# A change to a kernel

A Trainium2 kernel in raw Bass. Each change is traced through the code before it is run; then its result is given, and at the end why.

## The inputs

The reference program's inputs, by name, type and shape:

~~~text
x: float32 [4, 2048, 512]
ctx_768: float32 [4, 77, 384]
L0_xattn_W_text: float32 [512, 512]
L0_xattn_b_text: float32 [512]
L0_xattn_W_audio: float32 [384, 512]
L0_xattn_b_audio: float32 [512]
L0_xattn_W_out: float32 [512, 512]
L0_xattn_b_out: float32 [512]
L0_xattn_g1: float32 [512]
L0_xattn_beta1: float32 [512]
L0_xattn_g2: float32 [512]
L0_xattn_beta2: float32 [512]
L0_xattn_g_out: float32 [512]
L0_xattn_beta_out: float32 [512]
~~~

## The kernel

This version passes the check below. Parts that the changes do not touch are left out, as marked.

~~~python
from contextlib import ExitStack
import concourse.bass as bass
from concourse import mybir
F32 = mybir.dt.float32
F32R = mybir.dt.float32r
ALU = mybir.AluOpType
ACT = mybir.ActivationFunctionType
AX_X = mybir.AxisListType.X
P = 128
EPS = 1e-5
def cross_attention(nc, x, ctx, w_text, b_text, w_audio, b_audio, w_out, b_out,
                    g1, beta1, g2, beta2, g_out, beta_out, out):
    B, L, D = x.shape
    _, S, DA = ctx.shape
    H = w_text.shape[1]
    KD, KA, KH = D // P, DA // P, H // P
# ... lines 17 to 20 left out
    STEPS = B * L // ROWS
    PER_BATCH = L // ROWS
    BS = B * S
    KEYS = [(at, min(P, BS - at)) for at in range(0, BS, P)]
    SW = S + 3
    SC = S + 2
    NX = S + 1
    X_AT, X_ROW = 16, D + 96
    SC_AT = X_AT + D + 1
    HALF = SW + D // 2
# ... lines 31 to 40 stand in the diff
            return stack.enter_context(nc.sbuf_tensor(name, shape, dt))
        def sem(name):
            return stack.enter_context(nc.semaphore(name))
        psT = stack.enter_context(nc.psum_tensor("psT", [P, 512], F32))
        psY = stack.enter_context(nc.psum_tensor("psY", [P, T, 1024], F32))
        psE = stack.enter_context(nc.psum_tensor("psE", [P, 512], F32))
        psO = stack.enter_context(nc.psum_tensor("psO", [P, 512], F32))
        psD = stack.enter_context(nc.psum_tensor("psD", [P, 512], F32))
        B_BANK = (psY[:, 0, 0:512], psY[:, 1, 0:512])
        A_BANK = (psY[:, 0, 512:1024], psY[:, 1, 512:1024])
        ident = sb("ident", [P, P])
        proj = sb("proj", [P, B, KD, ROW_W], F32R)
# ... lines 53 to 55 left out
        score_d = psD[:, 0:BS].rearrange("p (b s) -> p b s", b=B)
        floor = psD[:, BS:BS + 2 * T]
# ... lines 58 to 62 left out
        x_hi = sb("x_hi", [P, 2, T, D], F32R)
# ... lines 64 to 73 left out
        prob = psD[:, BS + 2 * T:BS + 2 * T + T * S].rearrange("p (t s) -> p t s", t=T)
# ... lines 75 to 85 left out
        VECS = (g1, g2, beta2, b_audio, beta1, b_text)
        vec_rows = sb("vec_rows", [len(VECS) * KH, P])
        vec_cols = sb("vec_cols", [P, len(VECS) * KH])
        g1s = vec_cols[:, 0:KH]
        bt_rows = sb("bt_rows", [P, H])
        bo_rows = sb("bo_rows", [P, H])
        mask = sb("mask", [P, P])
        half = sb("half", [P, KD])
        gram_diag = sb("gram_diag", [P, KD])
# ... lines 95 to 101 stand in the diff
        pick = sb("pick", [4, 2, P], F32R)
        sums = sb("sums", [P, 16])
        vmean = sb("vmean", [P, 2, len(KEYS)])
        lin = sb("lin", [P, KD])
        wa = sb("wa", [P, KA, H])
        cxT = sb("cxT", [P, KA, BS])
        vT = sb("vT", [P, KH, BS])
        vT_hi = sb("vT_hi", [P, KH, BS], F32R)
        vT_lo = sb("vT_lo", [P, KH, BS], F32R)
# ... lines 111 to 132 left out
        ones_r, diag_hi, diag_lo = kg_lo[:, 0, 0:P], kg_lo[:, 1, :], kg_lo[:, 2, :]
        kT_hi, kT_lo = vT_hi, vT_lo
        assert len(KEYS) <= KA
        vb_hi = wa[:, 0:len(KEYS), :].bitcast(F32R)
        wt = xs_rows[:, 0:2, :, X_AT:X_AT + D].rearrange("p b t d -> p (b t) d")
        wo = xs_rows[:, 2:4, :, X_AT:X_AT + D].rearrange("p b t d -> p (b t) d")
        assert KH * D == B * H
        assert KH == B
        spare_hi = x_hi[:, 1].rearrange("p t d -> p (t d)")
# ... lines 142 to 148 stand in the diff
        wo_loaded = [sem(f"wo_loaded{n}") for n in range(2)]
        ctx_loaded, vec_loaded = sem("ctx_loaded"), sem("vec_loaded")
        bt_loaded, bo_loaded = sem("bt_loaded"), sem("bo_loaded")
        gs_loaded, t_copied = sem("gs_loaded"), sem("t_copied")
        mean_r_ready = sem("mean_r_ready")
        ident_ready, ones_ready, gain_ready = sem("ident_ready"), sem("ones_ready"), sem("gain_ready")
        cxT_psum, cxT_ready = sem("cxT_psum"), sem("cxT_ready")
        vec_psum, vec_ready = sem("vec_psum"), sem("vec_ready")
        vT_psum, vT_ready, vT_hi_ready, vT_lo_ready = sem("vT_psum"), sem("vT_ready"), sem("vT_hi_ready"), sem("vT_lo_ready")
# ... lines 158 to 173 left out
        extras_ready, lin_hi_ready, lin_lo_ready = sem("extras_ready"), sem("lin_hi_ready"), sem("lin_lo_ready")
        gram_sq_ready, gram_dot_ready, kept_ready, left_ready, root_ready = sem("gram_sq_ready"), sem("gram_dot_ready"), sem("kept_ready"), sem("left_ready"), sem("root_ready")
        root_cols_ready, root_psum, root_rows_ready = sem("root_cols_ready"), sem("root_psum"), sem("root_rows_ready")
        upper_ready, mask_ready, turned_psum = sem("upper_ready"), sem("mask_ready"), sem("turned_psum")
        turned_ready, gram_ready = sem("turned_ready"), sem("gram_ready")
        dve_own, pool_own, act_own = sem("dve_own"), sem("pool_own"), sem("act_own")
        W_BANK = (psT[:], B_BANK[0], psD[:], psO[:])
        V_BANK = (A_BANK[0], A_BANK[1], B_BANK[1], psE[:])
        VAL_BANK = (psT[:], B_BANK[0], A_BANK[1])
        KSQ = (kSq0, A_BANK[1][:, 0:BS], B_BANK[1][:, 0:BS], psE[:, 0:BS])
# ... lines 184 to 190 stand in the diff
        projB_psum, proj_psum = sem("projB_psum"), sem("proj_psum")
        part_ready, sc_ready, quad_ready = sem("part_ready"), sem("sc_ready"), sem("quad_ready")
        stat_ready = sem("stat_ready")
        rstd_ready = sem("rstd_ready")
        logits_ready = sem("logits_ready")
        max_ready = sem("max_ready")
        prob_ready = sem("prob_ready")
        inv_ready, probT_psum = sem("inv_ready"), sem("probT_psum")
# ... lines 199 to 205 left out
        SUM_P = {(LAST - 1, 0): psO[:], (LAST - 1, 1): A_BANK[0], (LAST, 0): A_BANK[1], (LAST, 1): B_BANK[1]}
# ... lines 207 to 212 left out
        def segments(n):
            at, w = KEYS[n]
            for q in range(B):
                for high, dst, row, first, last in PLACES:
                    lo, hi = max(q * S + first, at), min(q * S + last, at + w)
# ... lines 218 to 240 left out
        def _(sp):
# ... lines 242 to 251 left out
            def copy_gram(k):
                sp.wait_ge(gram_ready, k + 1)
                one = f32(proj[:, 0:1, k, SW:SW + D])
                sp.dma_start(f32(proj[:, 1:B, k, SW:SW + D]), one.to_broadcast([P, B - 1, D])).then_inc(t_copied, 16)
            def body(b, i, live):
                if live(0):
# ... lines 258 to 281 left out
                if live(6):
# ... lines 283 to 312 left out
        def _(pool):
            nc.gpsimd.memset(ident[:], 1.0).then_inc(pool_own, 1)
# ... lines 315 to 318 left out
            nc.gpsimd.affine_select(out=ident[:], in_=ident[:], compare_op=ALU.is_equal, fill=0.0, base=0,
# ... lines 320 to 326 left out
            for k in range(KD):
                for at in (0, A_AT):
                    nc.gpsimd.memset(f32(proj[:, :, k, at:at + SW]), 0.0).then_inc(pool_own, 1)
# ... lines 330 to 332 left out
            nc.gpsimd.memset(f32(proj[:, :, :, NX_A:NX_A + 1]), -1.0 / D).then_inc(extras_ready, 1)
# ... lines 334 to 338 left out
            nc.gpsimd.tensor_tensor(root[:], gram_left[:], half[:], ALU.pow).then_inc(root_ready, 1)
            def out_lo(k):
                pool.wait_ge(wo_hi_ready, k + 1)
                nc.gpsimd.tensor_tensor(wo_lo[:, k, :], wo[:, k, :], f32(wo_hi[:, k, :]), ALU.subtract).then_inc(wo_ready, 1)
            for k in range(KH):
                out_lo(k)
            def triangle(k):
                pool.wait_ge(pool_own, 5 + 2 * KD)
                pool.wait_ge(g_lo, k + 1)
                nc.gpsimd.tensor_tensor(rest[k][:, 0:P], f32(rest[k][:, 0:P]), mask[:], ALU.mult).then_inc(mask_ready, 1)
                at = SW + k * P
                nc.gpsimd.tensor_tensor(upper[:, k, :], f32(proj[:, 0, k, at:at + P]), mask[:], ALU.mult).then_inc(upper_ready, 1)
            triangle(0)
            triangle(1)
            triangle(2)
            triangle(3)
            pool.wait_ge(kvar_ready, 1)
            nc.gpsimd.tensor_tensor(krstd[:, 0:3], kvar[:, 0:3], neg_half[:, 0:3], ALU.pow).then_inc(krstd_ready, 1)
            def every_batch(cols):
# ... lines 358 to 368 stand in the diff
                nc.gpsimd.tensor_tensor(proj[:, 0, k, at:at + P], f32(proj[:, 0, k, at:at + P]), f32(upper[:, k, :]), ALU.add).then_inc(gram_ready, 1)
            pool.wait_ge(gs_loaded, 32)
            nc.gpsimd.tensor_scalar(gain[:], gain[:], float(H) ** 0.5, 0.0, ALU.mult, ALU.add).then_inc(gain_ready, 1)
            pool.wait_ge(gain_ready, 1)
            def gain_of(b, i, t, lag):
                q = (b - lag) % B
                wait_if_positive(pool, z_ready, T, i, T * (b - lag) + t + 1)
                nc.gpsimd.tensor_tensor(zs[:, q, t, :], zs[:, q, t, :], gain[:], ALU.mult).then_inc(zg_ready, 1)
            def shift_of(b, i, t, lag):
                q = (b - lag) % B
                wait_if_positive(pool, zg_ready, T, i, T * (b - lag) + t + 1)
                nc.gpsimd.tensor_tensor(zs[:, q, t, :], zs[:, q, t, :], shift[:], ALU.add).then_inc(out_ready, 1)
            def body(b, i, live):
                if live(2) or live(4):
                    wait_if_positive(pool, stat_ready, 1, i, b - 1)
                    nc.gpsimd.tensor_tensor(rstd[:, b, :], stat_eps[:, b, :], neg_half[:], ALU.pow).then_inc(rstd_ready, 1)
                if live(4):
                    q = (b - 4) % B
                    wait_if_positive(pool, rstd_ready, 1, i, b - 1)
# ... lines 388 to 396 stand in the diff
                pool.wait_ge(stat_ready, n)
                nc.gpsimd.tensor_tensor(rstd[:, q, at:at + w], stat_eps[:, q, at:at + w], neg_half[:, 0:w], ALU.pow).then_inc(rstd_ready, 1)
            def mean_shift(n, j):
                pool.wait_ge(rstd_ready, n)
                nc.gpsimd.tensor_tensor(shift2[:, j % B, :], sc[:, j % B, :, NX], rstd[:, j % B, T:2 * T], ALU.mult).then_inc(shift2_ready, 1)
            def late_gain(j, t):
                pool.wait_ge(z_ready, T * j + t + 1)
                nc.gpsimd.tensor_tensor(zs[:, j % B, t, :], zs[:, j % B, t, :], gain[:], ALU.mult).then_inc(zg_ready, 1)
            def late_shift(j, t):
                pool.wait_ge(zg_ready, T * j + t + 1)
                nc.gpsimd.tensor_tensor(zs[:, j % B, t, :], zs[:, j % B, t, :], shift[:], ALU.add).then_inc(out_ready, 1)
# ... lines 408 to 424 left out
        def _(act):
# ... lines 426 to 429 left out
            def load_row(row, v, loaded):
                act.dma_start(row[:], v.rearrange("(a h) -> a h", a=1).to_broadcast([P, H])).then_inc(loaded, 16)
            def text_sum(n, k):
                act.wait_ge(wt_loaded[k], 16)
                act.wait_ge(act_own, n + 1)
                nc.scalar.activation(waste_act[:, 0, :], wt[:, k, :], ACT.Copy, scale=-1.0 / H,
# ... lines 436 to 441 left out
            nc.scalar.activation(mean_r, mean_of, ACT.Copy).then_inc(mean_r_ready, 1)
            act.wait_ge(ones_ready, 2)
            nc.scalar.activation(ones_r, ones, ACT.Copy).then_inc(mean_r_ready, 1)
            def out_hi(n):
                act.wait_ge(wo_loaded[n], 16)
                for k in (2 * n, 2 * n + 1):
                    nc.scalar.activation(wo_hi[:, k, :], wo[:, k, :], ACT.Copy).then_inc(wo_hi_ready, 1)
# ... lines 449 to 455 left out
            for k in range(KH):
                act.wait_ge(wtT_psum, k + 1)
                nc.scalar.activation(wtT_hi[:, k, :], W_BANK[k], ACT.Copy).then_inc(wtT_hi_ready, 1)
            for k in range(KA):
                act.wait_ge(cxT_psum, k + 1)
                nc.scalar.activation(cxT[:, k, :], V_BANK[k][:, 0:BS], ACT.Copy).then_inc(cxT_ready, 1)
            act.wait_ge(gram_sq_ready, 1)
            gram_square(KD - 1)
            def t_hi(k):
                act.wait_ge(g_psum, k + 1)
                nc.scalar.activation(proj[:, 0, k, SW + k * P:SW + D], W_BANK[k][:, 0:D - k * P], ACT.Copy, scale=2.0).then_inc(g_hi, 1)
            act.wait_ge(vec_ready, 1)
# ... lines 468 to 475 stand in the diff
            load_row(bo_rows, b_out, bo_loaded)
            load_row(gain, g_out, gs_loaded)
            load_row(shift, beta_out, gs_loaded)
            t_hi(0)
            t_hi(1)
            for k in range(KH):
                act.wait_ge(kc_ready, k + 1)
                act.wait_ge(vT_hi_ready, KH)
# ... lines 484 to 486 left out
            for k, bank in enumerate((0, 0, 1, 2)):
                act.wait_ge(turned_psum, bank + 1)
                act.wait_ge(upper_ready, k + 1)
                nc.scalar.activation(proj[:, 0, k, SW:SW + (k + 1) * P], TURNED[k], ACT.Copy).then_inc(turned_ready, 1)
# ... lines 491 to 494 left out
            for k in range(KH):
# ... lines 496 to 498 left out
                if k >= 1:
                    act.wait_ge(kT_ready, k)
                    nc.scalar.activation(kg_hi[:, k - 1, :], kT[:, k - 1, :], ACT.Copy, scale=g1s[:, k - 1:k]).then_inc(kg_hi_ready, 1)
            act.wait_ge(kT_ready, KH)
            nc.scalar.activation(kg_hi[:, KH - 1, :], kT[:, KH - 1, :], ACT.Copy, scale=g1s[:, KH - 1:KH]).then_inc(kg_hi_ready, 1)
            def hi_part(b, i, t):
                wait_if_positive(act, xT_psum, T, i, T * b + t + 1)
                wait_if_positive(act, proj_psum, T, i, T * (b - 2) + t + 1)
                nc.scalar.activation(x_hi[:, b % 2, t, :], psT[:], ACT.Copy).then_inc(x_hi_ready, 1)
            def score_hi(k):
                act.wait_ge(m_psum, k + 1)
                nc.scalar.activation(proj[:, :, k, SCORE_A:SCORE_A + S],
                                     M_BANK[k][:, 0:BS].rearrange("p (b s) -> p b s", b=B), ACT.Copy).then_inc(m_hi, 1)
            def keys_hi(k):
                act.wait_ge(kT_ready, k + 1)
                act.wait_ge(val_psum, len(KEYS))
                nc.scalar.activation(kT_hi[:, k, :], kT[:, k, :], ACT.Copy).then_inc(kT_hi_ready, 1)
# ... lines 516 to 526 left out
            nc.scalar.activation(cd_rows[:, 0, :], C_BANK[0:4, 0:BS], ACT.Copy).then_inc(cd_hi_ready, 1)
# ... lines 528 to 535 left out
            def normalise(b, i, t):
# ... lines 537 to 541 left out
                nc.scalar.activation(zs[:, q, t, :], hid[:, b % 2, t, :], ACT.Identity,
                                     bias=shift2[:, q, t:t + 1], scale=rstd[:, b, T + t:T + t + 1]).then_inc(z_ready, 1)
# ... lines 544 to 551 left out
            def prob_round(b, i):
                wait_if_positive(act, prob_ready, T, i, T * (b - 2) + T)
                wait_if_positive(act, probT_psum, 1, i, b - 2)
                nc.scalar.activation(parts[:, :, S_B:S_B + S], prob, ACT.Copy).then_inc(prob_hi_ready, 1)
            def parts_out(b, i):
                wait_if_positive(act, probT_psum, 1, i, b - 1)
                wait_if_positive(act, mix_psum, T, i, T * (b - 4) + T)
                nc.scalar.activation(parts_t[:, b % 2, :, :, :].rearrange("p t h r -> p (t h r)"), psE[:], ACT.Copy).then_inc(parts_t_ready, 1)
            def body(b, i, live):
                if live(0):
                    hi_part(b, i, 0)
                if live(3):
                    square(b, i, 0)
                if live(4):
                    normalise(b, i, 0)
                if live(2):
                    exponentials(b, i)
                    prob_round(b, i)
                if live(0):
                    hi_part(b, i, 1)
                if live(2):
                    parts_out(b, i)
                if live(3):
                    square(b, i, 1)
                if live(4):
                    normalise(b, i, 1)
            def params(where, row, freed, count, made):
                act.wait_ge(freed, count)
                nc.scalar.activation(where, row[:], ACT.Copy).then_inc(made, 1)
            written_out(body)
            END = STEPS // B
            def sum_weight(j, t):
                act.wait_ge(prob_ready, T * j + t + 1)
                nc.scalar.activation(weight(j, t), ident[:], ACT.Copy, scale=prob_sum[:, j % B, t:t + 1]).then_inc(weight_ready, 1)
# ... lines 586 to 591 left out
            def last_round(t):
                act.wait_ge(prob_ready, T * LAST + t + 1)
                act.wait_ge(probT_psum, LAST)
                nc.scalar.activation(parts[:, t, S_B:S_B + S], prob[:, t, :], ACT.Copy).then_inc(prob_hi_ready, 1)
            def last_parts_out(t):
                act.wait_ge(probT_psum, LAST + t + 1)
                act.wait_ge(mix_psum, T * (LAST - 1))
                nc.scalar.activation(parts_t[:, LAST % 2, t, :, :].rearrange("p h r -> p (h r)"),
                                     psE[:, 2 * t * P:2 * (t + 1) * P], ACT.Copy).then_inc(parts_t_ready, 1)
# ... lines 601 to 607 left out
            square(0, END, 0)
            normalise(0, END, 0)
            exponentials(0, END)
            prob_round(0, END)
            sum_weight(LAST - 1, 0)
            normalise(0, END, 1)
            parts_out(0, END)
            sum_weight(LAST - 1, 1)
            square(0, END, 1)
# ... lines 617 to 628 left out
            normalise(1, END, 0)
            sum_square(LAST, 1)
        @block.vector
        def _(dve):
# ... lines 633 to 637 left out
            def centre_text(n):
# ... lines 639 to 641 left out
                link(nc.vector.tensor_scalar(sums[:, k:k + 1], sums[:, 8 + k:9 + k], -1.0 / H, None, ALU.mult))
                nc.vector.tensor_scalar(wt[:, k, :], wt[:, k, :], sums[:, k:k + 1], None, ALU.add).then_inc(wc_ready, 1)
                dve.wait_ge(act_own, n + 2)
                nc.vector.tensor_scalar(wt[:, k + 1, :], wt[:, k + 1, :], sums[:, k + 1:k + 2], None, ALU.add).then_inc(wc_ready, 1)
# ... lines 646 to 649 left out
            for k in range(KH):
                dve.wait_ge(wtT_hi_ready, k + 1)
                nc.vector.tensor_tensor(wtT_lo[:, k, :], W_BANK[k], f32(wtT_hi[:, k, :]), ALU.subtract).then_inc(wtT_lo_ready, 1)
            for k in (1, 2):
                nc.vector.tensor_tensor_reduce(out=waste_dve[:, k, 0:H], in0=wt[:, k, :], in1=wt[:, k, :], scale=1.0, scalar=0.0,
                                               op0=ALU.mult, op1=ALU.add, accum_out=gram_diag[:, k:k + 1]).then_inc(gram_dot_ready, 1)
            dve.wait_ge(gram_sq_ready, 2)
            dve.wait_ge(gram_dot_ready, 2)
            nc.vector.tensor_scalar(gram_kept[:], gram_diag[:], KEPT, None, ALU.mult).then_inc(kept_ready, 1)
            dve.wait_ge(kept_ready, 1)
            nc.vector.tensor_tensor(gram_left[:], gram_diag[:], f32(gram_kept[:]), ALU.subtract).then_inc(left_ready, 1)
# ... lines 661 to 664 left out
            link(nc.vector.tensor_scalar(sums[:, 5:6], sums[:, 4:5], -1.0 / H, None, ALU.mult))
            nc.vector.tensor_scalar(bt_rows[:], bt_rows[:], sums[:, 5:6], None, ALU.add).then_inc(bc_ready, 1)
            def t_lo(k):
                dve.wait_ge(g_hi, k + 1)
                nc.vector.scalar_tensor_tensor(rest[k], W_BANK[k][:, 0:D - k * P], 2.0, f32(proj[:, 0, k, SW + k * P:SW + D]),
                                               ALU.mult, ALU.subtract).then_inc(g_lo, 1)
            dve.wait_ge(vec_ready, 1)
            nc.vector.scalar_tensor_tensor(cd_cols[:, :, 0], vec_cols[:, 5 * KH:6 * KH], sums[:, 5:6], g1s, ALU.add, ALU.mult).then_inc(cd_cols_ready, 1)
            nc.vector.tensor_scalar(cd_cols[:, :, 1], vec_cols[:, 4 * KH:5 * KH], SCALE, None, ALU.mult).then_inc(cd_cols_ready, 1)
            dve.wait_ge(cd_cols_ready, 2)
            nc.vector.tensor_copy(cd_parts[:, :, 0:2], cd_cols[:]).then_inc(cd_parts_ready, 1)
            dve.wait_ge(cd_parts_ready, 1)
            nc.vector.tensor_tensor(cd_parts[:, :, 2:4], cd_cols[:], f32(cd_parts[:, :, 0:2]), ALU.subtract).then_inc(cd_parts_ready, 1)
            def linear(k):
                nc.vector.tensor_tensor_reduce(out=waste_dve[:, k, 0:H], in0=wt[:, k, :], in1=bt_rows[:], scale=2.0, scalar=0.0,
                                               op0=ALU.mult, op1=ALU.add, accum_out=lin[:, k:k + 1]).then_inc(lin_ready, 1)
            def keys_lo(k):
# ... lines 682 to 693 stand in the diff
                keys_lo(k)
                if k < 2:
# ... lines 696 to 702 stand in the diff
            def lo_part(b, i, t):
                wait_if_positive(dve, x_hi_ready, T, i, T * b + t + 1)
                nc.vector.tensor_tensor(x_lo[:, b % 2, t, :], psT[:], f32(x_hi[:, b % 2, t, :]),
                                        ALU.subtract).then_inc(x_lo_ready, 1)
            dve.wait_ge(mean_psum, 1)
            for k in range(KH):
                nc.vector.tensor_tensor(kT[:, k, :], vT[:, k, :], A_BANK[0][:, 0:BS], ALU.subtract).then_inc(kc_ready, 1)
            for k in range(1, KH):
# ... lines 711 to 713 left out
                nc.vector.tensor_tensor(kSqSum, kSq0 if k == 1 else kSqSum, KSQ[k], ALU.add).then_inc(ksqsum_ready, 1)
# ... lines 715 to 718 left out
            for n, (at, w) in enumerate(KEYS):
                last = nc.vector.tensor_scalar(kvar[0:w, n:n + 1], A_BANK[1][0:w, n:n + 1], EPS, None, ALU.add)
            last.then_inc(kvar_ready, 1)
            linear(KD - 1)
            dve.wait_ge(krstd_ready, 1)
            for n, (at, w) in enumerate(KEYS):
                nc.vector.tensor_scalar(diag_hi[0:w, at:at + w], ident[0:w, 0:w], krstd[0:w, n:n + 1], None, ALU.mult).then_inc(diag_ready, 1)
            for n, (at, w) in enumerate(KEYS):
                dve.wait_ge(diag_ready, n + 1)
                nc.vector.scalar_tensor_tensor(diag_lo[0:w, at:at + w], ident[0:w, 0:w], krstd[0:w, n:n + 1],
                                               f32(diag_hi[0:w, at:at + w]), ALU.mult, ALU.subtract).then_inc(diag_ready, 1)
            def value(n):
                w = KEYS[n][1]
                dve.wait_ge(val_psum, n + 1)
                nc.vector.tensor_tensor_reduce(out=vbuf[0:w, n, :], in0=VAL_BANK[n][0:w, :], in1=bo_rows[0:w, :], scale=1.0, scalar=0.0,
                                               op0=ALU.add, op1=ALU.add, accum_out=vmean[0:w, 0, n:n + 1]).then_inc(val_ready, 1)
                dve.wait_ge(val_ready, n + 1)
                nc.vector.tensor_scalar(vmean[0:w, 1, n:n + 1], vmean[0:w, 0, n:n + 1], -1.0 / H, None, ALU.mult).then_inc(vmean_ready, 1)
            def value_lo(n):
                w = KEYS[n][1]
                dve.wait_ge(val_hi_ready, n + 1)
                nc.vector.scalar_tensor_tensor(vbuf[0:w, n, :].bitcast(F32R), vbuf[0:w, n, :], vmean[0:w, 1, n:n + 1],
                                               f32(vb_hi[0:w, n, :]), ALU.add, ALU.subtract).then_inc(val_lo_ready, 1)
# ... lines 742 to 744 left out
            for k in range(KH):
                nc.vector.scalar_tensor_tensor(kT[:, k, :], kT[:, k, :], vec_cols[:, KH + k:KH + k + 1], A_BANK[0][:, 0:BS],
                                               ALU.mult, ALU.mult).then_inc(kn_ready, 1)
            for k in range(KH):
                dve.wait_ge(kg_hi_ready, k + 1)
                nc.vector.scalar_tensor_tensor(kg_lo[:, k, :], kT[:, k, :], g1s[:, k:k + 1], f32(kg_hi[:, k, :]),
                                               ALU.mult, ALU.subtract).then_inc(kg_lo_ready, 1)
            def score_lo(k):
                dve.wait_ge(m_hi, k + 1)
                nc.vector.tensor_tensor(proj[:, :, k, SCORE_B:SCORE_B + S], M_BANK[k][:, 0:BS].rearrange("p (b s) -> p b s", b=B),
                                        f32(proj[:, :, k, SCORE_A:SCORE_A + S]), ALU.subtract).then_inc(m_lo, 1)
            def keys_rest(k):
                dve.wait_ge(kT_hi_ready, k + 1)
                nc.vector.tensor_tensor(kT_lo[:, k, :], kT[:, k, :], f32(kT_hi[:, k, :]), ALU.subtract).then_inc(kT_lo_ready, 1)
# ... lines 759 to 761 left out
            for n in range(2):
                nc.vector.tensor_tensor(pick[:, n, :], ident[0:4, n:n + 1].to_broadcast([4, P]),
                                        ident[0:4, n + 2:n + 3].to_broadcast([4, P]), ALU.add).then_inc(pick_ready, 1)
# ... lines 765 to 771 left out
            nc.vector.tensor_tensor(cd_rows[:, 1, :], C_BANK[0:4, 0:BS], f32(cd_rows[:, 0, :]), ALU.subtract).then_inc(cd_rows_ready, 1)
# ... lines 773 to 778 left out
            nc.vector.tensor_tensor_reduce(out=waste_dve[:, 0, 0:H], in0=bt_rows[:], in1=bt_rows[:], scale=1.0, scalar=0.0,
                                           op0=ALU.mult, op1=ALU.add, accum_out=sums[:, 6:7]).then_inc(dve_own, 1)
# ... lines 781 to 783 left out
            def part_of_scores(b, i, t):
                q = (b - 1) % B
                wait_if_positive(dve, projB_psum, T, i, T * (b - 1) + t + 1)
                nc.vector.tensor_tensor(sc_part[:, t, :], psY[:, t, B_AT:B_AT + SC], score_c[:, q, :], ALU.add).then_inc(part_ready, 1)
            def scores_and_quad(b, i, t):
# ... lines 789 to 791 left out
                at = 512 + ROOT_A - HALF
                nc.vector.tensor_tensor(sc[:, q, t, :], psY[:, t, at:at + SC], sc_part[:, t, :], ALU.add).then_inc(sc_ready, 1)
                wait_if_positive(dve, sc_ready, T, i, T * (b - 1) + t + 1)
                nc.vector.tensor_tensor_reduce(out=waste_dve[:, t, 0:QUAD_W], in0=psY[:, t, QUAD_AT:QUAD_AT + QUAD_W],
                                               in1=xs_rows[:, q, t, X_AT - 1:X_AT - 1 + QUAD_W], scale=1.0, scalar=sums[:, 6:7],
                                               op0=ALU.mult, op1=ALU.add,
                                               accum_out=stat[:, (b + 1) % B, t:t + 1]).then_inc(quad_ready, 1)
            def guard(b, i, live):
                if (i, b) == (0, 2):
                    dve.wait_ge(cd_psum, 2)
                if live(2):
                    wait_if_positive(dve, quad_ready, T, i, T * (b - 2) + T)
                wait_if_positive(dve, sq_ready, T, i, T * (b - 4) + T)
                nc.vector.scalar_tensor_tensor(stat_eps[:, b, :], stat[:, b, :], H * EPS, floor, ALU.add, ALU.max).then_inc(stat_ready, 1)
            def residual(b, i, t):
# ... lines 807 to 810 left out
                nc.vector.scalar_tensor_tensor(hid[:, (b - 3) % 2, t, :], psO[:], inv_sum[:, q, t:t + 1],
                                               xs[:, q, t, :], ALU.mult, ALU.add).then_inc(hid_ready, 1)
            def shifted_logits(b, i):
# ... lines 814 to 817 left out
                for t in range(T):
                    nc.vector.scalar_tensor_tensor(logits[:, b % 2, t, :], sc[:, q, t, 1:1 + S], rstd[:, b, t:t + 1],
                                                   score_d[:, q, :], ALU.mult, ALU.add).then_inc(logits_ready, 1)
# ... lines 821 to 826 left out
            def prob_rest(b, i):
                wait_if_positive(dve, prob_hi_ready, 1, i, b - 1)
                nc.vector.tensor_tensor(parts[:, :, S_B + S:2 * S], prob[:, :, 0:S_A], f32(parts[:, :, S_B:S_B + S_A]), ALU.subtract)
                nc.vector.tensor_tensor(parts[:, :, 0:S_B], prob[:, :, S_A:S], f32(parts[:, :, S_B + S_A:S_B + S]),
                                        ALU.subtract).then_inc(prob_lo_ready, 1)
            def body(b, i, live):
                if live(2):
                    scores_and_quad(b - 1, i, 1)
                if live(2) or live(4):
                    guard(b, i, live)
                if live(3):
                    residual(b, i, 0)
                if live(0):
                    lo_part(b, i, 0)
                if live(2):
                    shifted_logits(b, i)
                if live(1):
                    part_of_scores(b, i, 0)
                    scores_and_quad(b, i, 0)
                if live(2):
                    prob_rest(b, i)
                if live(3):
                    residual(b, i, 1)
                if live(0):
                    lo_part(b, i, 1)
                if live(2):
                    inverse_sum(b, i)
                if live(1):
                    part_of_scores(b, i, 1)
            written_out(body)
            END = STEPS // B
            def gained(j, t):
# ... lines 859 to 862 left out
                nc.vector.scalar_tensor_tensor(zs[:, q, t, :], hid[:, j % 2, t, :], sc[:, q, t, NX:NX + 1], GAIN_P,
                                               ALU.add, ALU.mult).then_inc(gained_ready, 1)
            def gained_sum(j, t):
# ... lines 866 to 869 left out
                nc.vector.scalar_tensor_tensor(zs[:, q, t, :], SUM_P[j, t], mean_sum[:, j - LAST + 1, t:t + 1], gain[:],
                                               ALU.add, ALU.mult).then_inc(gained_ready, 1)
            def scaled(j, t, roots, gains):
# ... lines 873 to 876 left out
                nc.vector.scalar_tensor_tensor(zs[:, q, t, :], zs[:, q, t, :], rstd[:, q, T + t:T + t + 1], SHIFT_P,
                                               ALU.mult, ALU.add).then_inc(out_tail, 1)
            def score_guard(at, w, quads):
# ... lines 880 to 883 left out
                nc.vector.scalar_tensor_tensor(stat_eps[:, q, at:at + w], stat[:, q, at:at + w], H * EPS, floor[:, 0:w],
                                               ALU.add, ALU.max).then_inc(stat_ready, 1)
            def sum_guard(j, t, w):
                dve.wait_ge(sq_ready, T * j + t + w)
                dve.wait_ge(sums_ready, 2 * (j - LAST + 1) + 2)
                nc.vector.tensor_tensor(stat_eps[:, j % B, T + t:T + t + w], stat[:, j % B, T + t:T + t + w],
                                        eps_sum[:, j - LAST + 1, t:t + w], ALU.add).then_inc(stat_ready, 1)
            def sums_of(j):
                q, n = j % B, j - LAST + 1
                dve.wait_ge(prob_ready, T * j + T)
                nc.vector.tensor_tensor(mean_sum[:, n, :], sc[:, q, :, NX], prob_sum[:, q, :], ALU.mult).then_inc(sums_ready, 1)
                nc.vector.scalar_tensor_tensor(eps_sum[:, n, :], prob_sum[:, q, :], H * EPS, prob_sum[:, q, :],
                                               ALU.mult, ALU.mult).then_inc(sums_ready, 1)
            def last_logits(t):
# ... lines 898 to 900 left out
                nc.vector.scalar_tensor_tensor(logits[:, LAST % 2, t, :], sc[:, q, t, 1:1 + S], rstd[:, r, t:t + 1], score_d[:, q, :],
                                               ALU.mult, ALU.add).then_inc(logits_ready, 1)
                dve.wait_ge(logits_ready, T * LAST + t + 1)
                nc.vector.reduce_max(neg_max[:, q, t:t + 1], logits[:, LAST % 2, t, :], axis=AX_X, negate=True).then_inc(max_ready, 1)
            def last_rest(t):
                dve.wait_ge(prob_hi_ready, LAST + t + 1)
                nc.vector.tensor_tensor(parts[:, t, S_B + S:2 * S], prob[:, t, 0:S_A], f32(parts[:, t, S_B:S_B + S_A]), ALU.subtract)
                nc.vector.tensor_tensor(parts[:, t, 0:S_B], prob[:, t, S_A:S], f32(parts[:, t, S_B + S_A:S_B + S]),
                                        ALU.subtract).then_inc(prob_lo_ready, 1)
            scores_and_quad(-1, END, 1)
            guard(0, END, lambda lag: True)
            residual(0, END, 0)
            shifted_logits(0, END)
            part_of_scores(0, END, 0)
            scores_and_quad(0, END, 0)
            prob_rest(0, END)
            score_guard(0, 1, T * LAST + 1)
            residual(0, END, 1)
            last_logits(0)
            part_of_scores(0, END, 1)
            scores_and_quad(0, END, 1)
# ... lines 922 to 941 left out
        def _(pe):
            def parts3(a_hi, a_lo, b_hi, b_lo):
                return (a_hi, b_hi), (a_hi, b_lo), (a_lo, b_hi)
            def keep_busy(count, bank):
                for n in range(count):
                    nc.tensor.matmul(bank[:, 0:P], ident[:], ident[:], start=True, stop=True)
            def text_transposes(j):
                pe.wait_ge(wc_ready, j + 1)
                for k in range(KH):
                    last = nc.tensor.transpose(W_BANK[k][:, j * P:(j + 1) * P], wt[:, j, k * P:(k + 1) * P], ident[:])
                    if j == KD - 1:
                        last.then_inc(wtT_psum, 1)
            def audio_product(k):
                for j in range(KA):
                    last = nc.tensor.matmul(V_BANK[k][:, 0:BS], wa[:, j, k * P:(k + 1) * P], cxT[:, j, :],
                                            start=(j == 0), stop=(j == KA - 1))
                last.then_inc(vT_psum, 1)
# ... lines 959 to 965 left out
            nc.tensor.transpose(psE[:, 0:len(VECS) * KH], vec_rows[:], ident[0:len(VECS) * KH, 0:len(VECS) * KH]).then_inc(vec_psum, 1)
            pe.wait_ge(ctx_loaded, 16)
            for k in range(KA):
                for b in range(B):
                    last = nc.tensor.transpose(V_BANK[k][:, b * S:(b + 1) * S], cx[:, b, k * P:(k + 1) * P], ident[0:S, 0:S])
                last.then_inc(cxT_psum, 1)
            def gram(k):
                passes = [(h, a, w) for h in range(KH) for a, w in parts3(wtT_hi, wtT_lo, wtT_hi, wtT_lo)]
                for n, (h, a, w) in enumerate(passes):
                    if k == 0 and n % 3 == 0:
                        pe.wait_ge(wtT_lo_ready, h + 1)
                    nc.tensor.matmul(W_BANK[k][:, 0:D - k * P], a[:, h, k * P:(k + 1) * P], w[:, h, k * P:D],
                                     start=(n == 0), stop=False)
            def less_root(k):
                pe.wait_ge(root_rows_ready, 2)
                nc.tensor.matmul(W_BANK[k][:, 0:D - k * P], root_rows[:, 0, k * P:(k + 1) * P], root_rows[:, 1, k * P:D],
                                 start=False, stop=True).then_inc(g_psum, 1)
            gram(0)
            pe.wait_ge(wa_loaded, 16)
# ... lines 985 to 1000 stand in the diff
            pe.wait_ge(vT_lo_ready, KH)
            passes = [(k, v) for v in (vT_hi, vT_lo) for k in range(KH)]
            for n, (k, v) in enumerate(passes):
                last = nc.tensor.matmul(A_BANK[0][:, 0:BS], mean_r, v[:, k, :], start=(n == 0), stop=(n == len(passes) - 1))
            last.then_inc(mean_psum, 1)
            pe.wait_ge(ones_ready, 2)
            gram(2)
            less_root(2)
            gram(3)
            less_root(3)
            def turn(j):
                pe.wait_ge(mask_ready, j + 1)
                for k in range(j + 1):
                    last = nc.tensor.transpose(TURNED[j][:, k * P:(k + 1) * P], f32(rest[k][:, (j - k) * P:(j - k + 1) * P]), ident[:])
                if j > 0:
                    last.then_inc(turned_psum, 1)
            def values_product(n):
                at, keys = KEYS[n]
                passes = [(h, a, w) for h in range(KH) for a, w in parts3(vT_hi, vT_lo, wo_hi, wo_lo)]
                for m, (h, a, w) in enumerate(passes):
                    last = nc.tensor.matmul(VAL_BANK[n][0:keys, :], a[:, h, at:at + keys], w[:, h, :],
                                            start=(m == 0), stop=(m == len(passes) - 1))
                last.then_inc(val_psum, 1)
            def key_scales():
                pe.wait_ge(mean_r_ready, 2)
                pe.wait_ge(diag_ready, 2 * len(KEYS))
                for at, w in KEYS:
                    for n, d in enumerate((diag_hi, diag_lo)):
                        last = nc.tensor.matmul(A_BANK[0][:, at:at + w], ones_r[0:w, :], d[0:w, at:at + w], start=(n == 0), stop=(n == 1))
                last.then_inc(krows_psum, 1)
# ... lines 1031 to 1034 left out
            for n, (at, w) in enumerate(KEYS):
                last = nc.tensor.matmul(A_BANK[1][0:w, n:n + 1], kSqSum[:, at:at + w], mean_of[:, 0:1], start=True, stop=True)
            last.then_inc(kvar_psum, 1)
# ... lines 1038 to 1044 left out
            def transpose_x(b, i, t):
                pe.wait_ge(x_loaded[b][t], 16 * (i + 1))
                wait_if_positive(pe, x_lo_ready, T, i, T * b + t)
                for k in range(KD):
                    last = nc.tensor.transpose(psT[:, k * P:(k + 1) * P], xs[:, b, t, k * P:(k + 1) * P], ident[:])
                last.then_inc(xT_psum, 1)
            def score_weights(k):
                passes = [(h, a, w) for h in range(KH) for a, w in parts3(wtT_hi, wtT_lo, kg_hi, kg_lo)]
                for n, (h, a, w) in enumerate(passes):
                    if k == 0 and n % 3 == 0:
                        pe.wait_ge(kg_lo_ready, h + 1)
                    last = nc.tensor.matmul(M_BANK[k][:, 0:BS], a[:, h, k * P:(k + 1) * P], w[:, h, :],
                                            start=(n == 0), stop=(n == len(passes) - 1))
                last.then_inc(m_psum, 1)
            def constant_rows():
                pe.wait_ge(turned_ready, KD)
                pe.wait_ge(cd_parts_ready, 2)
                for m, (part, made) in enumerate(((kT_hi, kT_hi_ready), (kT_lo, kT_lo_ready))):
                    pe.wait_ge(made, KH)
                    for h in range(KH):
                        last = nc.tensor.matmul(C_BANK[0:4, 0:BS], cd_parts[:, h, :], part[:, h, :],
                                                start=(m == h == 0), stop=(m == 1 and h == KH - 1))
                last.then_inc(cd_rows_psum, 1)
            def constant(n, bank):
                for m in range(2):
                    last = nc.tensor.matmul(bank[:, 0:BS], pick[:, n, :], cd_rows[:, m, :], start=(m == 0), stop=(m == 1))
                last.then_inc(cd_psum, 1)
            pe.wait_ge(val_ready, 1)
            transpose_x(0, 0, 0)
            pe.wait_ge(g_lo, KD)
            score_weights(0)
            score_weights(1)
            transpose_x(0, 0, 1)
            pe.wait_ge(val_ready, len(KEYS))
            score_weights(2)
            constant_rows()
            score_weights(3)
# ... lines 1082 to 1088 stand in the diff
                wait_if_positive(pe, parts_t_ready, 1, i, b - 2)
                for t in range(T):
                    nc.tensor.transpose(psE[:, 2 * t * P:(2 * t + 1) * P], f32(parts[:, t, S_B:2 * S]), ident[:])
                    last = nc.tensor.transpose(psE[:, (2 * t + 1) * P:(2 * t + 2) * P], f32(parts[:, t, 0:P]), ident[:])
                last.then_inc(probT_psum, 1)
            def project(b, i, t, between=None):
                q, par = (b - 1) % B, (b - 1) % 2
                if isinstance(i, int) and (i, b, t) == (0, 2, 0):
                    pe.wait_ge(t_copied, 16 * KD)
# ... lines 1098 to 1102 left out
                for n in range(2 * KD):
# ... lines 1104 to 1107 left out
                    nc.tensor.matmul(psY[:, t, to:to + HALF], x_hi[:, par, t, k * P:(k + 1) * P],
                                     proj[:, q, k, right * HALF:(right + 1) * HALF], start=(k == 0), stop=False)
                wait_if_positive(pe, x_lo_ready, T, i, T * (b - 1) + t + 1)
                for k in range(2):
                    last = nc.tensor.matmul(psY[:, t, B_AT + SW + k * P:512], x_lo[:, par, t, k * P:(k + 1) * P],
                                            proj[:, q, k, SW + k * P:HALF], start=False, stop=(k == 1))
                last.then_inc(projB_psum, 1)
                if between is not None:
                    between(b, i)
                for k in range(KD):
                    skip = P if k == KD - 1 else 0
                    last = nc.tensor.matmul(psY[:, t, 512 + skip:512 + HALF], x_lo[:, par, t, k * P:(k + 1) * P],
                                            proj[:, q, k, HALF + skip:ROW_W], start=False, stop=(k == KD - 1))
                last.then_inc(proj_psum, 1)
            def mix(b, i, t, lag):
                q = (b - lag) % B
                wait_if_positive(pe, parts_t_ready, 1, i, b - lag + 1)
                if isinstance(i, int) and B * i + b - lag < B and t == 0:
                    pe.wait_ge(val_placed[q], 16 * SEGMENTS[q])
                wait_if_positive(pe, hid_ready, T, i, T * (b - lag) + t)
                for n, (v, rows) in enumerate(((val_a, P), (val_b, S + S_B))):
                    last = nc.tensor.matmul(psO[:], parts_t[0:rows, (b - lag) % 2, t, n, :], v[0:rows, q, :],
                                            start=(n == 0), stop=(n == 1))
                last.then_inc(mix_psum, 1)
            def body(b, i, live):
                if isinstance(i, int) and (i, b) == (0, 2):
# ... lines 1134 to 1139 stand in the diff
                    mix(b, i, 1, 3)
                if live(0):
# ... lines 1142 to 1149 stand in the diff
                pe.wait_ge(weight_ready, T * (j - LAST + 1) + t + 1)
                if j == LAST:
                    pe.wait_ge(quad_ready, T * STEPS)
                elif t == 0:
                    pe.wait_ge(hid_ready, T * (LAST - 1))
                else:
                    pe.wait_ge(quad_ready, T * LAST + 1)
                nc.tensor.matmul(SUM_P[j, t], weight(j, t), xs[:, j % B, t, :], start=True, stop=False)
            def mix_on(j, t):
                pe.wait_ge(parts_t_ready, j + 1 if j < LAST else LAST + t + 1)
                for n, (v, rows) in enumerate(((val_a, P), (val_b, S + S_B))):
                    last = nc.tensor.matmul(SUM_P[j, t], parts_t[0:rows, j % 2, t, n, :], v[0:rows, j % B, :],
                                            start=False, stop=(n == 1))
                last.then_inc(mix_psum, 1)
            def last_transposes(t):
                pe.wait_ge(prob_lo_ready, LAST + t + 1)
# ... lines 1166 to 1171 stand in the diff
            weighted(LAST - 1, 0)
            mix_on(LAST - 1, 0)
            weighted(LAST - 1, 1)
            last_transposes(0)
            mix_on(LAST - 1, 1)
            weighted(LAST, 0)
            mix_on(LAST, 0)
            last_transposes(1)
# ... lines 1180 to 1200 left out
~~~

## The check

Each version is built for the chip and then run in the instruction-level simulator with its race detector on. The run must end, and the outputs must be finite and agree with the reference within bounds. A version can fail by a data race, a semaphore race, a deadlock, NaN or inf, wrong values, a read of memory that it has not written, or a refusal by the build. The simulator fills memory that was never written with NaN and refuses most reads of bytes that still belong to an earlier tile.

## Change 1, to the kernel above

~~~diff
--- before.py
+++ after.py
@@ -31,10 +31,10 @@
     ROW_W = 2 * HALF
     B_AT = 512 - HALF
     QUAD_AT, QUAD_W = B_AT + SW - 1, D + 3
-    LIN_B, ROOT_B, SCORE_B = SW - 1, 0, 1
+    LIN_B, SCORE_B = SW - 1, 1
     A_AT = HALF + D // 2
     LIN_A, ROOT_A, SCORE_A, NX_A = A_AT, A_AT + 1, A_AT + 2, A_AT + 2 + S
-    KEPT = 1.0 - 2.0 ** -11
+    KEPT = 1.0 - 2.0 ** -12
     with ExitStack() as stack:
         f32 = lambda ap: ap.bitcast(F32)
         def sb(name, shape, dt=F32):
@@ -95,7 +95,7 @@
         gram_kept = sb("gram_kept", [P, KD], F32R)
         gram_left = sb("gram_left", [P, KD])
         root = sb("root", [P, KD])
-        root_cols = sb("root_cols", [P, KD, 4], F32R)
+        root_cols = sb("root_cols", [P, KD], F32R)
         cd_cols = sb("cd_cols", [P, KH, 2])
         cd_parts = sb("cd_parts", [P, KH, 4], F32R)
         cd_rows = sb("cd_rows", [4, 2, BS], F32R)
@@ -142,7 +142,7 @@
         spare_lo = x_lo[:, 1].rearrange("p t d -> p (t d)")
         rest = [spare_lo[:, 0:D], spare_lo[:, D:2 * D - P], spare_hi[:, 0:2 * P], spare_hi[:, 2 * P:3 * P]]
         upper = spare_hi[:, 3 * P:7 * P].rearrange("p (k n) -> p k n", k=KD)
-        root_rows = x_hi[0:3, 0]
+        root_rows = x_hi[0:1, 0]
         val_a, val_b = wo_hi, wo_lo
         wt_loaded = [sem(f"wt_loaded{k}") for k in range(KD)]
         wa_loaded = sem("wa_loaded")
@@ -184,7 +184,7 @@
         M_BANK = (psO[:], A_BANK[0], B_BANK[0], A_BANK[1])
         C_BANK, D_BANK = psE[:], psD[:]
         TURNED = (B_BANK[1][:, 0:P], B_BANK[1][:, P:3 * P], psE[:, 0:3 * P], psD[:])
-        ROOT_BANK = (psO[:], psD[:])
+        ROOT_BANK = psD[:]
         x_loaded = [[sem(f"x_loaded{b}{t}") for t in range(T)] for b in range(B)]
         out_stored = [sem(f"out_stored{b}") for b in range(B)]
         xT_psum, x_hi_ready, x_lo_ready = sem("xT_psum"), sem("x_hi_ready"), sem("x_lo_ready")
@@ -358,11 +358,9 @@
                 return cols.rearrange("p (a k) -> p a k", a=1).to_broadcast([P, B, KD])
             pool.wait_ge(lin_ready, KD)
             nc.gpsimd.tensor_copy(proj[:, :, :, LIN_A], every_batch(lin[:])).then_inc(lin_hi_ready, 1)
-            nc.gpsimd.tensor_copy(proj[:, :, :, ROOT_A], every_batch(f32(root_cols[:, :, 0]))).then_inc(lin_lo_ready, 1)
+            nc.gpsimd.tensor_copy(proj[:, :, :, ROOT_A], every_batch(f32(root_cols[:]))).then_inc(lin_lo_ready, 1)
             pool.wait_ge(lin_hi_ready, 1)
             nc.gpsimd.tensor_tensor(proj[:, :, :, LIN_B], every_batch(lin[:]), f32(proj[:, :, :, LIN_A]), ALU.subtract).then_inc(lin_lo_ready, 1)
-            nc.gpsimd.tensor_tensor(proj[:, :, :, ROOT_B], every_batch(f32(root_cols[:, :, 2])), every_batch(f32(root_cols[:, :, 2])),
-                                    ALU.add).then_inc(lin_lo_ready, 1)
             for k in range(KD):
                 pool.wait_ge(turned_ready, k + 1)
                 at = SW + k * P
@@ -388,9 +386,11 @@
                     nc.gpsimd.tensor_tensor(shift2[:, q, :], sc[:, q, :, NX], rstd[:, b, T:2 * T], ALU.mult).then_inc(shift2_ready, 1)
                 if live(5):
                     gain_of(b, i, 1, 5)
+                if live(4):
+                    gain_of(b, i, 0, 4)
+                if live(5):
                     shift_of(b, i, 1, 5)
                 if live(4):
-                    gain_of(b, i, 0, 4)
                     shift_of(b, i, 0, 4)
             written_out(body)
             def inverse_root(n, q, at, w):
@@ -468,8 +468,8 @@
             audio(0)
             out_hi(0)
             audio(1)
-            act.wait_ge(root_psum, 2)
-            nc.scalar.activation(root_rows[:, 0, :], ROOT_BANK[0][0:3, :], ACT.Copy).then_inc(root_rows_ready, 1)
+            act.wait_ge(root_psum, 1)
+            nc.scalar.activation(root_rows[:, 0, :], ROOT_BANK[0:1, :], ACT.Copy).then_inc(root_rows_ready, 1)
             out_hi(1)
             audio(2)
             audio(3)
@@ -682,12 +682,8 @@
                 dve.wait_ge(vT_hi_ready, k + 1)
                 nc.vector.scalar_tensor_tensor(vT_lo[:, k, :], V_BANK[k][:, 0:BS], vec_cols[:, 3 * KH + k:3 * KH + k + 1],
                                                f32(vT_hi[:, k, :]), ALU.add, ALU.subtract).then_inc(vT_lo_ready, 1)
-            def root_parts():
-                dve.wait_ge(root_ready, 1)
-                nc.vector.tensor_copy(root_cols[:], root[:].rearrange("p (k a) -> p k a", a=1).to_broadcast([P, KD, 4])).then_inc(root_cols_ready, 1)
-                dve.wait_ge(root_cols_ready, 1)
-                nc.vector.tensor_tensor(root_cols[:, :, 2], root[:], f32(root_cols[:, :, 0]), ALU.subtract).then_inc(root_cols_ready, 1)
-            root_parts()
+            dve.wait_ge(root_ready, 1)
+            nc.vector.tensor_copy(root_cols[:], root[:]).then_inc(root_cols_ready, 1)
             dve.wait_ge(bc_ready, 1)
             dve.wait_ge(wc_ready, KD)
             for k in range(KH):
@@ -696,7 +692,7 @@
                     linear(k)
                 if k == 1:
                     dve.wait_ge(root_psum, 1)
-                    nc.vector.tensor_scalar(root_rows[:, 1, :], ROOT_BANK[1][0:3, :], -1.0, None, ALU.mult).then_inc(root_rows_ready, 1)
+                    nc.vector.tensor_scalar(root_rows[:, 1, :], ROOT_BANK[0:1, :], -1.0, None, ALU.mult).then_inc(root_rows_ready, 1)
             linear(2)
             t_lo(0)
             t_lo(1)
@@ -985,16 +981,15 @@
             pe.wait_ge(cxT_ready, KA)
             audio_product(0)
             audio_product(1)
-            pe.wait_ge(root_cols_ready, 2)
-            for n, bank in ((1, ROOT_BANK[1]), (0, ROOT_BANK[0])):
-                for k in range(KD):
-                    last = nc.tensor.transpose(bank[0:3, k * P:(k + 1) * P], f32(root_cols[:, k, n:n + 3]), ident[:])
-                last.then_inc(root_psum, 1)
+            pe.wait_ge(root_cols_ready, 1)
+            for k in range(KD):
+                last = nc.tensor.transpose(ROOT_BANK[0:1, k * P:(k + 1) * P], f32(root_cols[:, k:k + 1]), ident[:])
+            last.then_inc(root_psum, 1)
             audio_product(2)
             pe.wait_ge(vec_ready, 1)
             audio_product(3)
+            gram(1)
             less_root(0)
-            gram(1)
             less_root(1)
             pe.wait_ge(mean_r_ready, 1)
             pe.wait_ge(vT_hi_ready, KH)
@@ -1082,7 +1077,7 @@
             pe.wait_ge(pick_ready, 2)
             pe.wait_ge(cd_rows_ready, 1)
             constant(0, C_BANK)
-            pe.wait_ge(lin_lo_ready, 3)
+            pe.wait_ge(lin_lo_ready, 2)
             pe.wait_ge(gram_ready, KD)
             def transpose_prob(b, i):
                 wait_if_positive(pe, prob_lo_ready, 1, i, b - 1)
@@ -1134,6 +1129,8 @@
                     constant(1, D_BANK)
                 if live(0):
                     transpose_x(b, i, 0)
+                if live(3):
+                    mix(b, i, 0, 3)
                 if live(1):
                     project(b, i, 0)
                 if live(3):
@@ -1142,8 +1139,6 @@
                     transpose_x(b, i, 1)
                 if live(1):
                     project(b, i, 1, transpose_prob if live(2) else None)
-                if live(2):
-                    mix(b, i, 0, 2)
             pipeline(pe, body, 2)
             END = STEPS // B
             def weighted(j, t):
@@ -1166,6 +1161,7 @@
                 pe.wait_ge(parts_t_ready, LAST + t)
                 nc.tensor.transpose(psE[:, 2 * t * P:(2 * t + 1) * P], f32(parts[:, t, S_B:2 * S]), ident[:])
                 nc.tensor.transpose(psE[:, (2 * t + 1) * P:(2 * t + 2) * P], f32(parts[:, t, 0:P]), ident[:]).then_inc(probT_psum, 1)
+            mix(0, END, 0, 3)
             project(0, END, 0)
             mix(0, END, 1, 3)
             project(0, END, 1, transpose_prob)
~~~

### Trace

1. Hunks in order.
   - ROOT_B is dropped from the column names. KEPT becomes 1 - 2^-12.
   - root_cols shrinks to [P, KD] F32R.
   - root_rows shrinks to partition 0 of x_hi slot 0.
   - ROOT_BANK shrinks from (psO, psD) to psD.
   - Pool: ROOT_A is copied from root_cols[:], the ROOT_B write is removed, and gain_of(b, i, 0, 4) moves ahead of shift_of(b, i, 1, 5).
   - ACT waits `root_psum, 1` and reads ROOT_BANK[0:1].
   - DVE makes root_cols with one copy and reads ROOT_BANK[0:1].
   - PE makes one set of KD transposes with one root_psum increment; gram(1) moves ahead of less_root(0).
   - The lin_lo_ready wait goes from 3 to 2.
   - mix(..., 0, 2) at the body's end becomes mix(..., 0, 3) in the next body, with one more mix at END.

2. Is column 0 of proj, the former ROOT_B, still written? Pool clears `proj[:, :, k, at:at + SW]` for `at in (0, A_AT)`, so column 0 holds 0.0. The first element of sc_part is then score_c's entry plus zero. Matmuls read a written zero.

3. Does the algebra still hold without the low part? Previously root_cols was (hi, hi, lo, hi), so the rows gave hi·hi + hi·lo + lo·hi, and ROOT_B carried 2·lo to match. Now the subtraction is hi·hi and ROOT_A is the same rounded hi. What less_root takes away is what the quadratic adds back. The diagonal is off its chosen kept value only by about 2·root·lo, which is tiny because root² is about 2^-12 of the diagonal.

4. Can KEPT = 1 - 2^-12 make gram_left negative, and the pow NaN? `gram_kept` is the scaled diagonal rounded to F32R. If F32R stores 11 mantissa bits, half a unit is 2^-12 of the binade, while the margin is at least 2^-12 of it. Rounding can then reach the diagonal but not pass it, and root is at worst 0. The Trainium skill does not say how many bits F32R keeps, so a small doubt stays.

5. Shapes: `transpose(ROOT_BANK[0:1, k*P:(k+1)*P], f32(root_cols[:, k:k+1]), ident[:])` takes [128, 1] to [1, 128]. Four of them fill columns 0 to 511 of psD, one bank. less_root contracts over one partition, both operands from x_hi[0:1, 0]. Legal.

6. Lifetime of psD as W_BANK[2]. Its wtT contents are read by ACT and DVE before wtT_lo_ready reaches 4, and gram(0) waits for that before the root transposes. gram(2) rewrites psD only after less_root(0), which waits `root_rows_ready, 2`, so both root reads are complete. gram(1) moved earlier writes only B_BANK[0], whose wtT contents the same wait has released. These PE writes are closed.

7. Who reads psD after root_psum = 1? On ACT, after audio(1): `act.wait_ge(root_psum, 1)` then `nc.scalar.activation(root_rows[:, 0, :], ROOT_BANK[0:1, :], ...)`. On DVE, in the key loop at k = 1: `dve.wait_ge(root_psum, 1)` then `nc.vector.tensor_scalar(root_rows[:, 1, :], ROOT_BANK[0:1, :], ...)`. Both read partition 0, columns 0 to 511, of the same bank and the same quadrant. Before the change ACT read psO and DVE read psD.

8. Does anything order those two reads? DVE reaches its read after keys_lo(1), which waits for vT_hi_ready = 2, an increment from ACT's audio(1). That is before ACT's root read in ACT's order, so it covers nothing later. ACT's root read increments root_rows_ready, and DVE does not wait on it before its own read. In the other direction ACT waits only for root_psum. The two engines are released by the same increment and each reads 512 elements, so overlap is likely if DVE has already finished linear(1), and always possible.

9. Is read against read a conflict? The Trainium skill's PSUM page says two engines on one bank × quadrant at once raise a collision, ScalarE read with VectorE read included. The printed code otherwise keeps such pairs apart: lo_part waits for x_hi_ready, score_lo for m_hi, the second cd_rows read for the first, and prob_rest waits for prob_hi_ready before reading psD. No printed pair of unordered reads in one bank serves as a counterexample. This suspicion stands.

10. root_cols reaching Pool: Pool waits `lin_ready, KD`. linear(1) in DVE order follows the copy, and the root_psum wait at k = 1 follows the PE transposes, which waited root_cols_ready. The last linear is later still, so the copy is complete. lin_lo_ready now gets two increments (ROOT_A and LIN_B), matching the wait of 2.

11. Pool order: zg_ready is incremented by gain(1, lag 5), then gain(0, lag 4). At step 5 those are counts 2 and 3. shift_of(1, lag 5) waits for 2, shift_of(0, lag 4) for 3. Both increments precede on the same queue and out_ready keeps its order. No cycle forms.

12. mix move: at step 3, mix(3, 0, 0, 3) has q = 0 and waits parts_t_ready ≥ 1. The old call at step 2 with lag 2 waited for the same 1. hid_ready ≥ T·(b - 3) is produced by residual(b - 1, 1), one body earlier on DVE. residual(b, 0) needs this mix, and it stands before project(b, 0), after transpose_x, whose x_lo_ready need is T·b from the previous body. No cycle. val_placed is taken for steps 3 to 6, which needs i = 1 as an int up to b = 2; the old lag-2 call already needed it at b = 0 and 1. pipeline's body is left out, so the b = 2 case rests on whole rounds being peeled.

13. END: `mix(0, END, 0, 3)` handles step STEPS - 3, which the last body no longer does. mix_psum keeps its count for parts_out.

14. Weighing: the zero column, the algebra, the lifetimes and the mix move close. The remaining fault is the shared psD read by ACT and DVE with only root_psum before both, during setup and so before the main loop. The forecast is a PSUM bank conflict. The doubt is whether the detector treats two reads as a conflict.

Verdict before the run: it fails with a data race (chance of passing: 27 in 100).

### Result

The version failed with a data race.

~~~text
PsumBankConflict: PSUM bank conflict (core 0): DVE READ(psD) and the earlier Activation READ(psD) both use PSUM bank 7, partitions 0-31, and nothing orders them: the earlier instruction is Activation instruction #28 and engine DVE is only synchronized with Activation instructions through #27.
Prior Instruction I-757 : ACT Activation wait:S[root_psum]>=1 out=[dt.float32r@x_hi_set:[[2048, 1], [1, 512]]] in=[dt.float32@psD_set:[[512, 1], [1, 512]], 0, 1, 0] func=ActivationFunctionType.Copy  update:S[root_rows_ready]++1
Current Instruction I-1771 : DVE TensorScalarPtr wait:S[root_psum]>=1 out=[dt.float32r@x_hi_set+512:[[2048, 1], [1, 512]]] in=[dt.float32@psD_set:[[512, 1], [1, 512]], -1] op0=AluOpType.mult reverse0=False op1=AluOpType.bypass reverse1=False apply_transpose=False is_tensor_scalar_addr=False is_scalar_tensor_tensor=False is_tensor_tensor_scan=False negate_second_output=False  update:S[root_rows_ready]++1
~~~

## Trying a fix

Steps 7 to 9 found this. I-757 is ACT's root read of psD, Activation #28; I-1771 is DVE's, synchronized only through #27. Both wait root_psum >= 1 in bank 7, partitions 0-31. DVE must wait for ACT's root_rows_ready increment; separate banks would undo the shared-transpose saving.

~~~diff
--- before.py
+++ after.py
@@ -693,4 +693,5 @@
                 if k == 1:
                     dve.wait_ge(root_psum, 1)
+                    dve.wait_ge(root_rows_ready, 1)
                     nc.vector.tensor_scalar(root_rows[:, 1, :], ROOT_BANK[0:1, :], -1.0, None, ALU.mult).then_inc(root_rows_ready, 1)
             linear(2)
~~~

The first root_rows_ready increment can only be ACT's, because DVE's own follows the new wait, so the reads are ordered. ACT's printed path to its read needs root_psum, whose root_cols copy DVE has already issued, so no cycle is expected; less_root still waits for 2. Left-out waits, the Pool tail order after the gain move and the rounding at the new KEPT could still hide a second fault. Chance of passing: 84 in 100.

The patched version passed the check.

The pass confirms that the wait on ACT's `root_rows_ready` increment orders the two reads without a deadlock; the patched version was not run on a chip. The patch cures the fault and adds only the order needed. It gives up DVE's chance to read psD before ACT. DVE's later work waited for ACT's root read already: `keys_lo(2)` waits for `vT_hi_ready` = 3, which by the order of the calls comes from `audio(2)`, after that read; the body of `audio` is left out. DVE's older `root_psum` wait is now redundant. The new `KEPT` and the moved calls were not tested alone.

## Why change 1 failed

The deciding rule is in the Trainium skill's PSUM page: two engines may not access one bank × quadrant together, reads included. In the kernel before the change, ACT read `ROOT_BANK[0]` in psO and DVE read `ROOT_BANK[1]` in psD, so separate banks protected these lines.

A chip could be harmed too: the page measured ScalarE-read against VectorE-read collisions raising `PSUM_COLLISION` and mostly returning wrong data. Whether these two reads would overlap in time on a chip was not measured.

The trace in hindsight. The forecast before the first run was right, and by the reported cause. Steps 7 to 9 decided it and hold on the point that matters: the order through `vT_hi_ready` stops before ACT's root read. Step 8 names `audio(1)` as the source of that increment although its body is left out, and step 9's remark on the `cd_rows` reads rests on an unprinted wait. Step 12 leans on the left-out `pipeline`. The result settles step 14's doubt that read against read counts. In the simulator and for the check's inputs, the patched version's pass settles step 4's NaN doubt and step 12's peeling doubt. The trace named no second fault, and none showed.

To carry over. When a change merges two PSUM banks into one, list every access to the merged bank, reads and writes, and check that something orders each pair on different engines that touches the same quadrant, read against read included; a shared producer semaphore orders neither reader against the other.
